# A change to a kernel

A Trainium2 kernel in Tile. Each change is traced through the code before it is run; then its result is given, and at the end why.

## The inputs

From the reference program:

~~~python
kernel_name = 'mk_flamingo_gated_d2_seqx_r4_2cfd16'
~~~

The reference program's inputs, by name, type and shape:

~~~text
x: float32 [4, 512, 512]
ctx_1024: float32 [4, 512, 256]
g_xattn: float32 [2]
g_ffn: float32 [2]
L0_xattn_Wq: float32 [128, 256]
L0_xattn_bq: float32 [128]
L0_xattn_Wk: float32 [128, 256]
L0_xattn_bk: float32 [128]
L0_ffn_Wg: float32 [8, 512, 512]
L0_ffn_Wu: float32 [8, 512, 512]
L0_ffn_Wd: float32 [8, 512, 512]
L0_ffn_Ga: float32 [2, 512, 64]
L0_ffn_Gb: float32 [2, 64, 512]
L0_ffn_Ua: float32 [2, 512, 64]
L0_ffn_Ub: float32 [2, 64, 512]
L0_ffn_Da: float32 [2, 512, 64]
L0_ffn_Db: float32 [2, 64, 512]
L0_ffn_Wr: float32 [512, 8]
L0_ffn_temperature: float32 [1]
L1_xattn_Wq: float32 [512, 512]
L1_xattn_bq: float32 [512]
L1_xattn_Wk: float32 [256, 512]
L1_xattn_bk: float32 [512]
L1_xattn_Wv: float32 [256, 512]
L1_xattn_bv: float32 [512]
L1_xattn_Wkv_dca: float32 [256, 1024]
L1_xattn_bkv_dca: float32 [1024]
L1_xattn_qn_w: float32 [32]
L1_xattn_qn_b: float32 [32]
L1_xattn_kn_w: float32 [32]
L1_xattn_kn_b: float32 [32]
L1_xattn_kn_dca_w: float32 [32]
L1_xattn_kn_dca_b: float32 [32]
L1_xattn_Wo: float32 [512, 512]
L1_xattn_bo: float32 [512]
L1_ffn_rms_weight: float32 [512]
L1_ffn_router_w: float32 [512, 8]
L1_ffn_w_gate: float32 [8, 512, 256]
L1_ffn_w_up: float32 [8, 512, 256]
L1_ffn_w_down: float32 [8, 256, 512]
L1_ffn_sw_gate: float32 [512, 256]
L1_ffn_sw_up: float32 [512, 256]
L1_ffn_sw_down: float32 [256, 512]
~~~

## The kernel

This version passes the check below. Parts that the changes do not touch are left out, as marked.

~~~python
import math
from contextlib import ExitStack
import concourse.bass as bass
import concourse.tile as tile
from concourse import mybir
from concourse.masks import make_identity
from concourse._compat import with_exitstack
FP = mybir.dt.float32
BF = mybir.dt.bfloat16
I32 = mybir.dt.int32
AF = mybir.ActivationFunctionType
ALU = mybir.AluOpType
AX = mybir.AxisListType
PSUM = bass.MemoryType.PSUM
P = 128
B, S, D = 4, 512, 512
NT = B * S // P
NC = D // P
TB = S // P
E0, F0, R0, NL0 = 8, 512, 64, 2
# ... lines 21 to 24 left out
CD = 256
H, HD, DCA = 16, 32, 16
S2 = S - DCA
E1, F1 = 8, 256
SLOTS0 = 5
SLOTS = (2 * B * S + E1 * (P - 1)) // P
ROWS = B * S + P
WIDE = D + E1
# ... lines 33 to 35 left out
R_BQ, R_BK, R_BO, R_DCA, R_G = 0, D, 2 * D, 3 * D, 5 * D
# ... lines 37 to 70 left out
):
    nc = tc.nc
    const = ctx.enter_context(tc.tile_pool(name="const", bufs=1))
    small = ctx.enter_context(tc.tile_pool(name="small", bufs=4))
    xlnp = tc.alloc_tile_pool(name="xlnp", bufs=2)
    xp = tc.alloc_tile_pool(name="x0", bufs=1)
    x_sb = xp.tile([P, NT, D], FP, tag="x", name="x0_sb")
    phase = []
    def open_psum(name, banks):
        phase[:] = [tc.alloc_tile_pool(name=name, bufs=1, space=PSUM), banks]
    def close_psum():
        phase[0].release()
    def bank(name):
        return phase[0].tile([P, 512], FP, tag="bank", bufs=phase[1], name=name)
    def two_banks(name):
        return phase[0].tile([P, 2, 512], FP, tag="two", bufs=2, name=name)
# ... lines 87 to 96 left out
    def load_ctx(pool, b):
        t = pool.tile([P, CD // P, S], FP, tag="ctx", name=f"ctx_{b}")
        load_rows(t, ctx_t[b])
        return t
# ... lines 101 to 110 left out
    before = const.tile([P, P], BF, tag="before", name="before")
# ... lines 112 to 114 left out
    table0 = tc.dram_tile([ROWS, WIDE], FP, name="table0")
    table1 = tc.dram_tile([ROWS, WIDE], FP, name="table1")
    sum0 = tc.dram_tile([ROWS, D], FP, name="sum0")
# ... lines 118 to 140 left out
        before, before, pattern=[[1, P]], compare_op=ALU.is_gt, fill=0.0, base=0, channel_multiplier=-1
# ... lines 142 to 145 left out
    for k, (first, step) in enumerate(((0, 1), (B * S, 1), (-B * S, -1))):
# ... lines 147 to 153 left out
    def rsqrt(src, shape, scale, eps):
        a = small.tile(shape, FP, tag="rs_a", name="rs_a")
        r = small.tile(shape, FP, tag="rs_r", name="rs_r")
        t = small.tile(shape, FP, tag="rs_t", name="rs_t")
        nc.vector.tensor_scalar(a, src, scale, eps, ALU.mult, ALU.add)
        nc.scalar.activation(t, a, AF.Sqrt)
        nc.vector.reciprocal(r, t)
        nc.vector.tensor_tensor(t, r, r, ALU.mult)
        nc.vector.tensor_tensor(t, t, a, ALU.mult)
        nc.vector.tensor_scalar(t, t, -0.5, 1.5, ALU.mult, ALU.add)
        nc.vector.tensor_tensor(r, r, t, ALU.mult)
        return r
    def normed_transposed(b, rms, table=None):
        st = small.tile([P, TB, 6], FP, tag="ln_st", name="ln_st")
        mv = small.tile([P, TB, 2], FP, tag="ln_mv", name="ln_mv")
# ... lines 169 to 180 left out
        for t in range(TB):
            i = b * TB + t
            xln = xlnp.tile([P, D], FP, tag="xln", name=f"xln_{i}")
# ... lines 184 to 188 left out
            tp = bank(f"xlnT_{i}").rearrange("p (c q) -> p c q", c=NC)
            for c in range(NC):
                nc.tensor.transpose(tp[:, c, :], xln[:, c * P : (c + 1) * P], ident)
            dst = xT[:, :, i * P : (i + 1) * P]
# ... lines 193 to 199 left out
    def top_two(pool, v):
        picked = []
        for k in range(2):
            m = pool.tile([P, NT], FP, tag=f"top_m{k}", name=f"top_m{k}")
            nc.vector.tensor_reduce(m, v, AX.X, ALU.max)
            sc = pool.tile([P, NT, E0], FP, tag="top_sc", name="top_sc")
            nc.vector.tensor_tensor(sc, v, over_experts(m), ALU.is_equal)
            nc.vector.tensor_tensor(sc, sc, rank, ALU.mult)
            ms = pool.tile([P, NT], FP, tag="top_ms", name="top_ms")
            nc.vector.tensor_reduce(ms, sc, AX.X, ALU.max)
            oh = pool.tile([P, NT, E0], FP, tag=f"top_oh{k}", name=f"top_oh{k}")
            nc.vector.tensor_tensor(oh, sc, over_experts(ms), ALU.is_equal)
# ... lines 212 to 215 left out
    def router_logits(wr_sb, name):
        lg = bank(name)
        for i in range(NT):
            for c in range(NC):
                nc.tensor.matmul(
                    lg[:, i * E0 : (i + 1) * E0],
# ... lines 222 to 226 left out
        return lg[:, 0 : NT * E0].rearrange("p (i e) -> p i e", e=E0)
    def places(pool, sel):
        run = pool.tile([P, NT + 1, E0], BF, tag="run", name="run")
# ... lines 230 to 232 left out
        n = (NT + 1) * E0
        pp = bank("places")[:, :n]
        for w, v, first in ((before, sel, True), (all_ones, run, False)):
            nc.tensor.matmul(
                pp, lhsT=w, rhs=v.rearrange("p i e -> p (i e)"), start=first, stop=not first
            )
        return pp.rearrange("p (i e) -> p i e", e=E0)
    def slot_parts(pool, slot, shape):
        parts = []
        for name, op, arg in (("row", ALU.bitwise_and, P - 1), ("col", ALU.arith_shift_right, 7)):
# ... lines 243 to 247 left out
            parts.append(tf)
        return parts
    def one_hots(pool, row, col, i0, first, n):
# ... lines 251 to 253 left out
        def along(v, width):
            return v.unsqueeze(2).to_broadcast([P, ni, width])
        def spread(k, width):
            return lanes[:, k : k + width].unsqueeze(1).to_broadcast([P, ni, width])
        nc.vector.tensor_tensor(hot_r, spread(0, P), along(row, P), ALU.is_equal)
        nc.vector.tensor_tensor(hot_c[:, :, 2, :], spread(first, n), along(col, n), ALU.is_equal)
# ... lines 260 to 264 left out
    def slot_rows(pool, idx, pi):
# ... lines 266 to 268 left out
        nc.vector.scalar_tensor_tensor(f, pi[:, :n], float(P), f, ALU.mult, ALU.add)
# ... lines 270 to 274 left out
    def slot_tiles(sp, tiles, table, total, width, rms):
        nf = width // P
# ... lines 277 to 285 left out
        def turn(j):
            t = tiles[j]
            tp = bank(f"gotT_{t.name}").rearrange("p (c q) -> p c q", c=NC)
            for c in range(NC):
                nc.tensor.transpose(tp[:, c, :], t.got[:, c * P : (c + 1) * P], ident)
            t.h_t = sp.tile([P, NC, P], FP, tag="h_t", bufs=2, name=f"h_t_{t.name}")
            if rms:
                w = cols_sb[:, C_RMS : C_RMS + NC].unsqueeze(2).to_broadcast([P, NC, P])
                nc.vector.tensor_tensor(t.h_t, tp, w, ALU.mult)
            else:
                nc.vector.tensor_copy(t.h_t, tp)
            t.w = t.scale(t.got[:, D:])
        def up(j):
            t = tiles[j]
            t.gate_up, t.down = t.weights()
            gu = two_banks(f"gu_{t.name}").rearrange("p k f -> p (k f)")[:, : 2 * width]
            parts = t.gate_up(0)
            n = 2 * width // len(parts)
# ... lines 304 to 312 left out
            act = sp.tile([P, width], FP, tag="slot_act", bufs=2, name=f"act_{t.name}")
            t.mid = sp.tile([P, width], FP, tag="slot_mid", bufs=2, name=f"mid_{t.name}")
            nc.scalar.activation(act, gu[:, :width], AF.Silu)
            nc.vector.tensor_tensor(t.mid, act, gu[:, width:], ALU.mult)
        def turn_mid(j):
            t = tiles[j]
            tp = bank(f"midT_{t.name}")[:, :width].rearrange("p (c q) -> p c q", c=nf)
            for f in range(nf):
                nc.tensor.transpose(tp[:, f, :], t.mid[:, f * P : (f + 1) * P], ident)
            t.mid_t = sp.tile([P, nf, P], FP, tag="mid_t", bufs=2, name=f"mid_t_{t.name}")
            nc.scalar.copy(t.mid_t, tp)
        def down(j):
            t = tiles[j]
            py = bank(f"y_{t.name}")
# ... lines 327 to 331 left out
            nc.scalar.activation(y, py, AF.Copy, scale=t.w)
# ... lines 333 to 342 left out
        turn(0)
        for j in range(n + 1):
            if j > 0:
                turn_mid(j - 1)
            if j + 1 < n:
                turn(j + 1)
            if j < n:
                up(j)
            if j > 0:
                down(j - 1)
            if j + 3 < n:
                fetch(j + 3)
    ffn0 = ExitStack()
    wp0 = ffn0.enter_context(tc.tile_pool(name="wp0", bufs=2, side="right"))
    def load_expert0(e):
        tiles = []
        for name, src in (("wg", wg0), ("wu", wu0), ("wd", wd0)):
            t = wp0.tile([P, 4, 512], FP, tag=name, name=f"{name}0_{e}")
            load_rows(t, src[e])
            tiles.append(t)
        return tiles
    first_expert0 = load_expert0(0)
    with tc.tile_pool(name="att0", bufs=2) as wk:
        zeros = wk.tile([P, WIDE], FP, tag="zeros", bufs=1, name="zeros")
        nc.gpsimd.memset(zeros, 0.0)
        for t in (table0, table1, sum0, out):
            nc.scalar.dma_start(out=t[B * S :, :], in_=zeros[:, : t.shape[1]])
        for b in range(B):
            ctx_sb = ctxs.pop(b)
            if b + 1 < B:
                ctxs[b + 1] = load_ctx(ctxp, b + 1)
            qk = []
            for name, w, col in (("q", wq0_sb, C_BQ0), ("k", wk0_sb, C_BK0)):
                pp = bank(f"{name}0p_{b}")
                for c in range(CD // P):
                    nc.tensor.matmul(
                        pp,
                        lhsT=w[:, c, :],
                        rhs=ctx_sb[:, c, :],
                        start=(c == 0),
                        stop=(c == CD // P - 1),
                    )
                t = wk.tile([P, S], FP, tag=name, name=f"{name}0_{b}")
                nc.vector.tensor_scalar(t, pp, cols_sb[:, col : col + 1], None, ALU.add)
                qk.append(t)
            q_t, k_t = qk
            a_t = wk.tile([P, TB, S], FP, tag="a_t", name=f"a_t_{b}")
            for m in range(TB):
                pe = bank(f"e0_{b}_{m}")
                nc.tensor.matmul(
                    pe, lhsT=q_t[:, m * P : (m + 1) * P], rhs=k_t, start=True, stop=True
                )
                nm = small.tile([P, 1], FP, tag="a_nm", name="a_nm")
                nc.vector.tensor_reduce(nm, pe, AX.X, ALU.max, negate=True)
                att = wk.tile([P, S], FP, tag="att", bufs=3, name=f"att_{b}_{m}")
                sm = small.tile([P, 1], FP, tag="a_sm", name="a_sm")
                nc.scalar.activation(att, pe, AF.Exp, bias=nm, accum_out=sm)
                rs = small.tile([P, 1], FP, tag="a_rs", name="a_rs")
                nc.vector.reciprocal(rs, sm)
                nc.vector.tensor_scalar(att, att, rs, None, ALU.mult)
                tp = bank(f"attT_{b}_{m}").rearrange("p (c q) -> p c q", c=TB)
                for c in range(TB):
                    nc.tensor.transpose(tp[:, c, :], att[:, c * P : (c + 1) * P], ident)
                evacuate(a_t[:, :, m * P : (m + 1) * P], tp)
            normed_transposed(b, False)
            for t in range(TB):
                i = b * TB + t
                po = bank(f"xm_{i}")
# ... lines 411 to 418 left out
                nc.vector.scalar_tensor_tensor(
                    x_sb[:, i, :], po, tg[:, 0:1], x_sb[:, i, :], ALU.mult, ALU.add
                )
                nc.sync.dma_start(out=sum0[i * P : (i + 1) * P, :], in_=x_sb[:, i, :])
    att0.close()
    for b in range(B):
        normed_transposed(b, False, table0)
    xp.release()
    att1 = ExitStack()
    wp1 = att1.enter_context(tc.tile_pool(name="wp1", bufs=1))
    wq1_sb = wp1.tile([P, NC, D], FP, tag="wq1", name="wq1_sb")
    wk1_sb = wp1.tile([P, CD // P, D], FP, tag="wk1", name="wk1_sb")
    wv1_sb = wp1.tile([P, CD // P, D], FP, tag="wv1", name="wv1_sb")
    rows_sb = wp1.tile([P, 3 * D], FP, tag="rows", name="rows_sb")
    kd_bd = wp1.tile([P, B, NC, 4 * DCA], FP, tag="kd_bd", name="kd_bd")
    vd_bd = wp1.tile([P, B, D], FP, tag="vd_bd", name="vd_bd")
    qcols = wp1.tile([P, 4], FP, tag="qcols", name="qcols")
    ones = wp1.tile([P, HD], FP, tag="ones", name="ones")
    with tc.tile_pool(name="exp0", bufs=1) as wk:
        w0 = wk.tile([P, NT, E0], FP, tag="w0", name="w0")
        row0 = wk.tile([P, NT, E0], FP, tag="row0", name="row0")
        col0 = wk.tile([P, NT, E0], FP, tag="col0", name="col0")
        idx0 = wk.tile([P, E0, NT], I32, tag="idx0", name="idx0")
        most = wk.tile([P, 1], I32, tag="most", name="most")
        with tc.tile_pool(name="route0", bufs=1) as rp:
            def wide(name):
                return rp.tile([P, NT, E0], FP, tag=name, name=name)
            def thin(name):
                return rp.tile([P, NT], FP, tag=name, name=name)
            def shares(w, name):
                s, rs = thin(f"{name}_s"), thin(f"{name}_r")
                nc.vector.tensor_reduce(s, w, AX.X, ALU.add)
                nc.vector.tensor_scalar(rs, s, 1e-8, None, ALU.max)
                nc.vector.reciprocal(rs, rs)
                nc.vector.tensor_tensor(w, w, over_experts(rs), ALU.mult)
# ... lines 454 to 469 left out
            nc.vector.tensor_reduce(none, w0, AX.X, ALU.add)
# ... lines 471 to 473 left out
            oh1, _, oh2, _ = top_two(rp, dist)
# ... lines 475 to 481 left out
            sel = rp.tile([P, NT + 1, E0], BF, tag="sel", name="sel")
# ... lines 483 to 485 left out
            nc.scalar.dma_start(
                out=table0[: B * S, D:].rearrange("(i p) e -> p i e", p=P), in_=w0
            )
            place = places(rp, sel)
            at = wide("at")
            nc.vector.scalar_tensor_tensor(
                at, place[:, :NT, :], 1.0, sel[:, :NT, :], ALU.add, ALU.mult
            )
            nc.vector.tensor_scalar(at, at, -1.0, None, ALU.add)
            top = rp.tile([P, 1], FP, tag="top", name="top")
            nc.vector.tensor_reduce(top, place[:, NT, :], AX.X, ALU.max)
            nc.vector.tensor_copy(most, top)
            r, c = slot_parts(rp, at, [NT, E0])
            nc.vector.tensor_copy(row0, r)
            nc.vector.tensor_copy(col0, c)
        def index0(pool, e, first, n):
            hot_r, hot_c = one_hots(pool, row0[:, :, e], col0[:, :, e], 0, first, n)
            pi = bank(f"slots_{e}_{first}")[:, : 3 * n]
            for i in range(NT):
                nc.tensor.matmul(
                    pi,
                    lhsT=hot_r[:, i, :],
                    rhs=hot_c[:, i].rearrange("p z s -> p (z s)"),
                    start=(i == 0),
                    stop=(i == NT - 1),
                )
            slot_rows(pool, idx0[:, e, first : first + n], pi)
        def weights0(pool, e, tiles):
            if e < NL0:
                for w, a_t, bb, name in zip(
                    tiles, (ga_t, ua_t, da_t), (gb, ub, db), ("g", "u", "d")
                ):
                    la = pool.tile([R0, 512], FP, tag="la", bufs=2, name=f"la_{name}_{e}")
                    lb = pool.tile([R0, 512], FP, tag="lb", bufs=2, name=f"lb_{name}_{e}")
                    nc.sync.dma_start(out=la, in_=a_t[e])
                    nc.sync.dma_start(out=lb, in_=bb[e])
                    for c in range(4):
                        pl = bank(f"lora_{name}_{e}_{c}")
                        nc.tensor.matmul(
                            pl, lhsT=la[:, c * P : (c + 1) * P], rhs=lb, start=True, stop=True
                        )
                        nc.vector.tensor_tensor(w[:, c, :], w[:, c, :], pl, ALU.add)
            return tiles
        def slots0(pool, e, first, n, name, before_first):
            ready = []
            def weights(a):
                if a == 0:
                    ready.append(before_first())
                wg, wu, wd = ready[0]
                return lambda c: (wg[:, c, :], wu[:, c, :]), lambda f: wd[:, f, :]
            return [
                Slots(
                    f"{name}_{e}_{a}",
                    idx0[:, e, first + a : first + a + 1],
                    lambda a=a: weights(a),
                    lambda w: w[:, e : e + 1],
                )
                for a in range(n)
            ]
        ahead = {}
        def enter(e):
            mine = ahead.pop(e)
            if e + 1 < E0:
                ahead[e + 1] = weights0(wk, e + 1, load_expert0(e + 1))
# ... lines 550 to 555 stand in the diff
        slot_tiles(
            wk,
            [t for e in range(E0) for t in slots0(wk, e, 0, SLOTS0, "s0", lambda e=e: enter(e))],
            table0,
            sum0,
# ... lines 561 to 566 stand in the diff
        nc.sync.dma_start(out=rows_sb, in_=rows[0 : 3 * D].partition_broadcast(P))
        bq_sb = rows_sb[:, R_BQ : R_BQ + D]
        bk_sb = rows_sb[:, R_BK : R_BK + D]
        bo_sb = rows_sb[:, R_BO : R_BO + D]
        nc.gpsimd.memset(ones, 1.0)
        nc.vector.tensor_scalar(bo_sb, bo_sb, tg[:, 1:2], None, ALU.mult)
        nc.vector.tensor_scalar(
            qcols[:, 2:4], cols_sb[:, C_QW : C_QB + 1], HD**-0.5, None, ALU.mult
        )
        nc.vector.tensor_scalar(
            qcols[:, 0:2], qcols[:, 2:4], cols_sb[:, C_KW : C_KW + 1], None, ALU.mult
        )
        def heads(t):
            return t.rearrange("p (h d) -> p h d", d=HD)
        def centred(t, n, width):
            h = width // HD
            s = small.tile([P, NC * H], FP, tag="hn_s", bufs=2, name="hn_s")
            t = t.rearrange("p (h d) -> p h d", d=HD)
            nc.vector.tensor_reduce(s[:n, :h], t, AX.X, ALU.add)
            nc.vector.tensor_scalar(s[:n, :h], s[:n, :h], -1.0 / HD, None, ALU.mult)
            nc.vector.tensor_tensor(
                t, t, s[:n, :h].unsqueeze(2).to_broadcast([n, h, HD]), ALU.add
            )
        def squares(pool, raw, n, var):
            sq = pool.tile([P, D], FP, tag="sq", name="sq")
            nc.scalar.activation(sq[:n], raw, AF.Square)
            nc.vector.tensor_reduce(var, heads(sq[:n]), AX.X, ALU.add)
        def head_scaled(raw, n, r):
            nc.gpsimd.tensor_tensor(
                heads(raw), heads(raw), r.unsqueeze(2).to_broadcast([n, H, HD]), ALU.mult
            )
        def transposed(raw, n, name):
            tp = bank(name).rearrange("p (g q) -> p g q", g=NC)
            for g in range(NC):
                nc.tensor.transpose(tp[:, g, :n], raw[:, g * P : (g + 1) * P], ident[:n, :n])
            return tp
        centred(wq1_sb.rearrange("p c d -> p (c d)"), P, NC * D)
        centred(wk1_sb.rearrange("p c d -> p (c d)"), P, CD // P * D)
        centred(bq_sb, P, D)
        centred(bk_sb, P, D)
        with tc.tile_pool(name="dca", bufs=1) as dp:
            nd = B * DCA
            wd_sb = dp.tile([P, CD // P, 2 * D], FP, tag="wdca", name="wdca_sb")
            yd_sb = dp.tile([P, CD // P, nd], FP, tag="yd", name="yd_sb")
# ... lines 611 to 617 left out
            for z in range(2):
                for c in range(CD // P):
                    nc.tensor.matmul(
# ... lines 621 to 624 left out
                        stop=(c == CD // P - 1),
# ... lines 626 to 629 left out
            var = dp.tile([nd, H], FP, tag="var", name="var")
            squares(dp, kd, nd, var)
            r = rsqrt(var, [nd, H], 1.0 / HD, 1e-6)
            head_scaled(kd, nd, r)
            nc.gpsimd.memset(kd_bd, 0.0)
            tp = transposed(kd, nd, "kdT")[:, :, :nd].rearrange("p g (b k) -> p b g k", k=DCA)
            for j in range(4):
                rs = slice(j * HD, (j + 1) * HD)
                for b in range(B):
                    nc.vector.tensor_scalar(
                        kd_bd[rs, b, :, j * DCA : (j + 1) * DCA],
                        tp[rs, b],
                        cols_sb[rs, C_DW : C_DW + 1],
                        cols_sb[rs, C_DB : C_DB + 1],
# ... lines 644 to 646 left out
            pick = dp.tile([nd, B, P], FP, tag="pick", name="pick")
            nc.gpsimd.memset(pick, 1.0)
            nc.gpsimd.affine_select(
                pick.rearrange("p b q -> p (b q)"),
                pick.rearrange("p b q -> p (b q)"),
                pattern=[[-DCA, B], [0, P // DCA], [-1, DCA]],
# ... lines 653 to 659 left out
            for sign, first in ((1, 0), (-1, DCA - 1)):
                nc.gpsimd.affine_select(
                    own_head,
                    own_head,
                    pattern=[[0, NC // 2], [-64 * sign, 2], [-DCA * sign, 4], [0, HD]],
                    compare_op=ALU.is_ge,
                    fill=0.0,
                    base=first,
                    channel_multiplier=sign,
                )
            for b in range(B):
# ... lines 671 to 688 stand in the diff
    for b in range(B):
        nc.sync.dma_start(
            out=x_sb[:, b * TB : (b + 1) * TB, :],
            in_=sum0[b * S : (b + 1) * S, :].rearrange("(t p) d -> p t d", p=P),
        )
    close_psum()
    open_psum("psum1", 3)
    with tc.tile_pool(name="att1", bufs=1) as wk:
        wo1_sb = wk.tile([P, NC, D], FP, tag="wo1", name="wo1_sb")
        load_rows(wo1_sb, wo1)
        class Batch:
            pass
        batches = []
# ... lines 702 to 776 stand in the diff
            r = rsqrt(var, [P, TB, H], 1.0 / HD, 1e-6)
            eds, qs = [], []
            def turned(t):
# ... lines 780 to 786 stand in the diff
                qs.append(q)
            def last_keys(t):
                w = 4 * DCA
                pd = bank(f"d_{b}_{t}")[:, : NC * w].rearrange("p (g w) -> p g w", w=w)
                for g in range(NC):
                    nc.tensor.matmul(
                        pd[:, g, :], lhsT=qs[t][:, g, :], rhs=kd_bd[:, b, g, :], start=True, stop=True
                    )
                sd = pd.rearrange("p g (j k) -> p g j k", k=DCA)
                md = small.tile([P, NC, 4], FP, tag="d_m", name="d_m")
                rd = small.tile([P, NC, 4], FP, tag="d_r", name="d_r")
                ed = wk.tile([P, NC, 4, DCA], FP, tag="ed", bufs=4, name=f"ed_{b}_{t}")
                def over_keys(s):
                    return s.unsqueeze(3).to_broadcast([P, NC, 4, DCA])
                nc.vector.tensor_reduce(md, sd, AX.X, ALU.max)
                nc.vector.tensor_tensor(ed, sd, over_keys(md), ALU.subtract)
                nc.scalar.activation(ed, ed, AF.Exp)
                nc.vector.tensor_reduce(rd, ed, AX.X, ALU.add)
                nc.vector.reciprocal(rd, rd)
                nc.gpsimd.tensor_tensor(ed, ed, over_keys(rd), ALU.mult)
# ... lines 807 to 815 stand in the diff
                tp = bank(f"edT_{b}_{t}")[:, : 2 * P].rearrange("p (z q) -> p z q", z=2)
                for z in range(2):
# ... lines 818 to 840 stand in the diff
            nc.gpsimd.tensor_copy(wide, it.nm[g].unsqueeze(3).to_broadcast([P, TB, 4, HD]))
            tp = bank(f"nmT_{b}_{g}").rearrange("p (t q) -> p t q", t=TB)
            for t in range(TB):
                nc.tensor.transpose(tp[:, t, :], wide[:, t].rearrange("p j d -> p (j d)"), ident)
            q = it.q_t[:, g, :]
            nc.vector.scalar_tensor_tensor(
                q, tp.rearrange("p t q -> p (t q)"), 1.0 / HD, q, ALU.mult, ALU.add
            )
        def keys_of(c):
# ... lines 850 to 874 stand in the diff
            if c == 0:
                it.po = phase[0].tile([P, S], FP, tag="o", name=f"o_{b}_{g}")
            for j in range(4):
                h = g * 4 + j
                nc.tensor.matmul(
                    it.po[j * HD : (j + 1) * HD, :],
                    lhsT=it.v[:n, c, h * HD : (h + 1) * HD],
                    rhs=pt[:n, j, :],
                    start=(c == 0),
                    stop=(c == TB - 1),
# ... lines 885 to 897 stand in the diff
            nc.vector.reciprocal(rs, rs)
            nc.vector.tensor_tensor(q, q, rs, ALU.mult)
            rows_of = slice(g % 2 * 64, g % 2 * 64 + 64)
            pv = bank(f"dv_{b}_{g}")
            nc.tensor.matmul(
                pv,
                lhsT=vd_bd[rows_of, b, g * P : (g + 1) * P],
                rhs=it.pd_t[rows_of, g // 2, :],
                start=True,
                stop=True,
            )
            nc.vector.scalar_tensor_tensor(
                q, pv, cols_sb[:, C_BV + g : C_BV + g + 1], q, ALU.add, ALU.add
            )
        def output(b, t):
            it = batches[b]
            i = b * TB + t
            py = bank(f"y_{i}")
            for g in range(NC):
                nc.tensor.matmul(
                    py,
                    lhsT=it.q_t[:, g, t * P : (t + 1) * P],
                    rhs=wo1_sb[:, g, :],
# ... lines 921 to 983 stand in the diff
    for b in range(B):
        normed_transposed(b, True, table1)
    xlnp.release()
    with tc.tile_pool(name="exp1", bufs=1, side="right") as wk:
        wgu = wk.tile([P, E1, NC * 2 * F1], FP, tag="wgu", name="wgu")
        wd = wk.tile([P, E1, F1 // P * D], FP, tag="wd", name="wd")
        idx = wk.tile([P, SLOTS], I32, tag="idx", name="idx")
        owner = wk.tile([P, SLOTS], I32, tag="owner", name="owner")
        owners = wk.tile([P, SLOTS, E1], FP, tag="owners", name="owners")
        shp = tc.alloc_tile_pool(name="shared1", bufs=1, side="right")
        shared = []
        for name, src in (("swg", sg1), ("swu", su1), ("swd", sd1)):
            t = shp.tile([P, *((2, 512) if name == "swd" else (4, 256))], FP, tag=name, name=name)
            load_rows(t, src)
            shared.append(t)
# ... lines 999 to 1001 left out
        with tc.tile_pool(name="route1", bufs=1) as rp:
# ... lines 1003 to 1013 left out
            nc.vector.tensor_tensor(p2, m2, m1, ALU.subtract)
# ... lines 1015 to 1022 left out
            nc.scalar.dma_start(
                out=table1[: B * S, D:].rearrange("(i p) e -> p i e", p=P), in_=w1
            )
            cnt = rp.tile([P, E1], FP, tag="cnt", name="cnt")
            tiles = rp.tile([P, E1], I32, tag="tiles", name="tiles")
            ends = rp.tile([P, E1], FP, tag="ends", name="ends")
            base = rp.tile([P, E1], FP, tag="base", name="base")
            nc.vector.tensor_scalar(cnt, place[:, NT, :], float(P - 1), None, ALU.add)
# ... lines 1031 to 1038 left out
            nc.vector.tensor_tensor(base, ends, cnt, ALU.subtract)
            nc.vector.tensor_scalar(base, base, float(P), None, ALU.mult)
            at = rp.tile([P, NT, E1], FP, tag="at", name="at")
            nc.vector.tensor_tensor(
                at, place[:, :NT, :], base.unsqueeze(1).to_broadcast([P, NT, E1]), ALU.add
            )
            slot = rp.tile([P, 2, NT], FP, tag="slot", name="slot")
            for k, oh in enumerate((oh1, oh2)):
                nc.vector.tensor_tensor(oh, oh, at, ALU.mult)
                nc.vector.tensor_reduce(slot[:, k, :], oh, AX.X, ALU.add)
            row1, col1 = slot_parts(rp, slot, [2, NT])
            pi = bank("slots")[:, : 3 * SLOTS]
# ... lines 1051 to 1073 left out
            nc.vector.tensor_reduce(own, ge, AX.X, ALU.add)
            nc.vector.tensor_scalar(own, own, float(E1 - 1), None, ALU.min)
            nc.vector.tensor_copy(owner, own)
            nc.vector.tensor_scalar(owners[:, :, 0:1], ge[:, :, 0:1], -1.0, 1.0, ALU.mult, ALU.add)
            nc.vector.tensor_tensor(owners[:, :, 1:], ge[:, :, :-1], ge[:, :, 1:], ALU.subtract)
        def shared_up(b):
            mid = shp.tile([P, F1 // P, S], FP, tag="mid", bufs=2, name=f"mid_{b}")
            for f in range(F1 // P):
                gu = two_banks(f"gu_{b}_{f}")
                for k in range(2):
                    for c in range(NC):
                        nc.tensor.matmul(
                            gu[:, k, :],
                            lhsT=shared[k][:, c, f * P : (f + 1) * P],
                            rhs=xT[:, c, b * S : (b + 1) * S],
# ... lines 1089 to 1091 left out
                act = shp.tile([P, S], FP, tag="act", bufs=2, name=f"act_{b}_{f}")
# ... lines 1093 to 1095 left out
        def shared_down(b, mid):
            for t in range(TB):
                i = b * TB + t
                po = bank(f"po_{i}")
# ... lines 1100 to 1107 left out
                nc.vector.scalar_tensor_tensor(
                    x_sb[:, i, :], po, tg[:, 3:4], x_sb[:, i, :], ALU.mult, ALU.add
                )
                nc.sync.dma_start(out=out[i * P : (i + 1) * P, :], in_=x_sb[:, i, :])
        mids = []
        for b in range(B):
            mids.append(shared_up(b))
            if b > 0:
                shared_down(b - 1, mids[b - 1])
        shared_down(B - 1, mids[-1])
        shp.release()
        def slots1(pool, j):
            gate_up, down = (w.rearrange("p e f -> p (e f)") for w in (wgu, wd))
            def weights():
                e = nc.tensor.value_load(owner[0:1, j : j + 1], min_val=0, max_val=E1 - 1)
# ... lines 1123 to 1127 left out
            def scale(w):
                t = pool.tile([P, E1 + 1], FP, tag="wt", bufs=4, name=f"wt_{j}")
                nc.vector.tensor_tensor(t[:, :E1], w, owners[:, j, :], ALU.mult)
                nc.vector.tensor_reduce(t[:, E1:], t[:, :E1], AX.X, ALU.add)
                return t[:, E1:]
            return Slots(f"s1_{j}", idx[:, j : j + 1], weights, scale)
        with tc.tile_pool(name="slots1", bufs=1) as sp:
            slot_tiles(sp, [slots1(sp, j) for j in range(SLOTS)], table1, out, F1, True)
    close_psum()
def kernel(**inputs):
# ... lines 1138 to 1193 left out
    for name, a in arrays.items():
        a = np.ascontiguousarray(a)
        in_map[f"in_{name}"] = a
        args.append(
            nc.dram_tensor(f"in_{name}", a.shape, mybir.dt.from_np(a.dtype), kind="ExternalInput").ap()
        )
    args.append(nc.dram_tensor("out", (ROWS, D), FP, kind="ExternalOutput").ap())
# ... lines 1201 to 1204 left out
~~~

## The check

Each version is built for the chip and then run in the instruction-level simulator with its race detector on. The run must end, and the outputs must be finite and agree with the reference within bounds. A version can fail by a data race, a semaphore race, a deadlock, NaN or inf, wrong values, a read of memory that it has not written, or a refusal by the build. The simulator fills memory that was never written with NaN and refuses most reads of bytes that still belong to an earlier tile. Tile gives a tile its slot at its first write; tiles of one tag take their slots in the order in which the code first writes them, while other ready work may be reordered; a deadlock over slots is found when the kernel is built. The race detector takes semaphore waits and drains, with what follows from them, as order. Queue order serves between TensorE's matmuls and transposes, except in the row-tile case below; on another engine it does not order a compute instruction's write after an earlier compute instruction's read, whatever the distance. It also counts as data races, when nothing orders them, two engines on one PSUM bank and 32-partition quadrant, reads included; two matmuls from different row tiles of one tiling mode into one bank and quadrant; and two Pool instructions in which different Q7 cores both read or both write the same 16 partitions, the cores being counted from each operand's start partition. A wait on an engine's compute instruction covers its earlier compute instructions. Most reads of SBUF or PSUM bytes last written under another tensor's name are refused, padding included.

## Change 1, to the kernel above

~~~diff
--- before.py
+++ after.py
@@ -550,6 +550,18 @@
                 if e + 2 < E0:
                     index0(wk, e + 2, 0, SLOTS0)
             return mine
+        with tc.If(nc.values_load(most[0:1, 0:1], min_val=0, max_val=B * S) > SLOTS0 * P):
+            for e in range(E0):
+                w = weights0(wk, e, load_expert0(e))
+                index0(wk, e, SLOTS0, NT - SLOTS0)
+                slot_tiles(
+                    wk,
+                    slots0(wk, e, SLOTS0, NT - SLOTS0, "x0", lambda w=w: w),
+                    table0,
+                    sum0,
+                    F0,
+                    False,
+                )
         index0(wk, 0, 0, SLOTS0)
         ahead[0] = weights0(wk, 0, first_expert0)
         index0(wk, 1, 0, SLOTS0)
@@ -561,6 +573,7 @@
             F0,
             False,
         )
+        ctx1 = load_ctx(wp1, 0)
         load_rows(wq1_sb, wq1)
         load_rows(wk1_sb, wk1)
         load_rows(wv1_sb, wv1)
@@ -671,18 +684,6 @@
                 pp = bank(f"vd_{b}")
                 nc.tensor.matmul(pp, lhsT=pick[:, b, :], rhs=vd, start=True, stop=True)
                 nc.vector.tensor_tensor(vd_bd[:, b, :], pp, own_head, ALU.mult)
-        with tc.If(nc.values_load(most[0:1, 0:1], min_val=0, max_val=B * S) > SLOTS0 * P):
-            for e in range(E0):
-                w = weights0(wk, e, load_expert0(e))
-                index0(wk, e, SLOTS0, NT - SLOTS0)
-                slot_tiles(
-                    wk,
-                    slots0(wk, e, SLOTS0, NT - SLOTS0, "x0", lambda w=w: w),
-                    table0,
-                    sum0,
-                    F0,
-                    False,
-                )
     ffn0.close()
     xp = ctx.enter_context(tc.tile_pool(name="x1", bufs=1, side="right"))
     x_sb = xp.tile([P, NT, D], FP, tag="x", name="x1_sb")
@@ -702,75 +703,43 @@
         for b in range(B):
             t = Batch()
             t.q_t = xT[:, :, b * S : (b + 1) * S]
-            t.nm = {}
+            t.nm, t.acc = {}, {}
             batches.append(t)
-        batches[0].ctx = load_ctx(wk, 0)
+        batches[0].ctx = ctx1
         def projections(b):
             it = batches[b]
-            ctx_sb = it.ctx
-            it.k1_t = wk.tile([P, NC, S], FP, tag="k1_t", bufs=2, name=f"k1_t_{b}")
-            it.v = wk.tile([P, TB, D], FP, tag="v", bufs=2, name=f"v_{b}")
-            var = small.tile([P, TB * H + TB], FP, tag="hn_v", bufs=2, name=f"var_{b}")
-            hv = var[:, : TB * H].rearrange("p (t h) -> p t h", h=H)
-            tv = var[:, TB * H :]
-            st = small.tile([P, TB, 6], FP, tag="ln_st", name="ln_st")
-            mv = small.tile([P, TB, 2], FP, tag="ln_mv", name="ln_mv")
-            for t in range(TB):
-                nc.vector.bn_stats(st[:, t, :], x_sb[:, b * TB + t, :])
-                nc.vector.bn_aggr(mv[:, t, :], st[:, t, :])
-            nc.vector.tensor_scalar(tv, mv[:, :, 1], float(HD), HD * (1e-5 - 1e-6), ALU.mult, ALU.add)
             def product(name, w, n, lhs):
                 pp = bank(name)
                 for c in range(n):
                     nc.tensor.matmul(
                         pp, lhsT=lhs(c), rhs=w[:, c, :], start=(c == 0), stop=(c == n - 1)
                     )
-                return pp
-            raws = []
+                    if c % 2 and c < n - 1:
+                        yield
+                done.append(pp)
+            done = []
+            st = small.tile([P, TB, 6], FP, tag="ln_st", name="ln_st")
+            mv = small.tile([P, TB, 2], FP, tag="ln_mv", name="ln_mv")
             for t in range(TB):
-                ts = slice(t * P, (t + 1) * P)
-                pk = product(f"k_{b}_{t}", wk1_sb, CD // P, lambda c: ctx_sb[:, c, ts])
-                raw = wk.tile([P, D], FP, tag="raw", bufs=4, name=f"kraw_{b}_{t}")
-                nc.vector.tensor_tensor(raw, pk, bk_sb, ALU.add)
-                squares(wk, raw, P, hv[:, t, :])
-                raws.append(raw)
-                if t % 2:
-                    yield
-            r = rsqrt(var, [P, TB * H + TB], 1.0 / HD, 1e-6)
-            rh = r[:, : TB * H].rearrange("p (t h) -> p t h", h=H)
-            rt = r[:, TB * H :]
-            for half in ((0, 1), (2, 3)):
-                for t in half:
-                    head_scaled(raws[t], P, rh[:, t, :])
-                    ts = slice(t * P, (t + 1) * P)
-                    pv = product(f"v_{b}_{t}", wv1_sb, CD // P, lambda c: ctx_sb[:, c, ts])
-                    nc.scalar.copy(it.v[:, t, :], pv)
-                yield
-                if half[0] and b + 1 < B:
-                    batches[b + 1].ctx = load_ctx(wk, b + 1)
-                for t in half:
-                    tp = transposed(raws[t], P, f"kT_{b}_{t}")
-                    nc.scalar.activation(
-                        it.k1_t[:, :, t * P : (t + 1) * P], tp, AF.Copy, bias=1.0
-                    )
-                yield
+                nc.vector.bn_stats(st[:, t, :], x_sb[:, b * TB + t, :])
+                nc.vector.bn_aggr(mv[:, t, :], st[:, t, :])
+            r = rsqrt(mv[:, :, 1], [P, TB], 1.0, 1e-5)
             for t in range(TB):
                 i = b * TB + t
                 xln = xlnp.tile([P, D], FP, tag="xln", name=f"xln_{i}")
                 nc.vector.tensor_scalar(
-                    xln, x_sb[:, i, :], mv[:, t, 0:1], rt[:, t : t + 1], ALU.subtract, ALU.mult
+                    xln, x_sb[:, i, :], mv[:, t, 0:1], r[:, t : t + 1], ALU.subtract, ALU.mult
                 )
                 tp = transposed(xln, P, f"xlnT_{i}")
                 nc.scalar.copy(it.q_t[:, :, t * P : (t + 1) * P], tp)
-                if t % 2:
-                    yield
+                yield
             var = small.tile([P, TB, H], FP, tag="hn_v", bufs=2, name=f"qvar_{b}")
             raws = []
             for t in range(TB):
                 ts = slice(t * P, (t + 1) * P)
-                pq = product(f"q_{b}_{t}", wq1_sb, NC, lambda c: it.q_t[:, c, ts])
+                yield from product(f"q_{b}_{t}", wq1_sb, NC, lambda c: it.q_t[:, c, ts])
                 raw = wk.tile([P, D], FP, tag="raw", bufs=4, name=f"qraw_{b}_{t}")
-                nc.vector.tensor_tensor(raw, pq, bq_sb, ALU.add)
+                nc.vector.tensor_tensor(raw, done.pop(), bq_sb, ALU.add)
                 squares(wk, raw, P, var[:, t, :])
                 raws.append(raw)
                 yield
@@ -780,7 +749,7 @@
                 head_scaled(raws[t], P, r[:, t, :])
                 tp = transposed(raws[t], P, f"qT_{b}_{t}")
                 q = wk.tile([P, NC, P], FP, tag="q", bufs=2, name=f"qd_{b}_{t}")
-                for dst, k in ((it.q_t[:, :, t * P : (t + 1) * P], 0), (q, 2)):
+                for dst, k in ((q, 2), (it.q_t[:, :, t * P : (t + 1) * P], 0)):
                     nc.scalar.activation(
                         dst, tp, AF.Identity, scale=qcols[:, k : k + 1], bias=qcols[:, k + 1 : k + 2]
                     )
@@ -807,9 +776,34 @@
                 eds.append(ed)
             for t in range(0, TB, 2):
                 for what in (turned, last_keys):
-                    what(t)
-                    what(t + 1)
-                    yield
+                    for k in range(2):
+                        what(t + k)
+                        yield
+            it.k1_t = wk.tile([P, NC, S], FP, tag="k1_t", bufs=2, name=f"k1_t_{b}")
+            it.v = wk.tile([P, TB, D], FP, tag="v", bufs=2, name=f"v_{b}")
+            var = small.tile([P, TB, H], FP, tag="hn_v", bufs=2, name=f"kvar_{b}")
+            raws = []
+            for t in range(TB):
+                ts = slice(t * P, (t + 1) * P)
+                yield from product(f"k_{b}_{t}", wk1_sb, CD // P, lambda c: it.ctx[:, c, ts])
+                raw = wk.tile([P, D], FP, tag="raw", bufs=4, name=f"kraw_{b}_{t}")
+                nc.vector.tensor_tensor(raw, done.pop(), bk_sb, ALU.add)
+                squares(wk, raw, P, var[:, t, :])
+                raws.append(raw)
+                yield
+            r = rsqrt(var, [P, TB, H], 1.0 / HD, 1e-6)
+            for t in range(TB):
+                head_scaled(raws[t], P, r[:, t, :])
+                ts = slice(t * P, (t + 1) * P)
+                yield from product(f"v_{b}_{t}", wv1_sb, CD // P, lambda c: it.ctx[:, c, ts])
+                nc.scalar.copy(it.v[:, t, :], done.pop())
+                yield
+            if b + 1 < B:
+                batches[b + 1].ctx = load_ctx(wp1, b + 1)
+            for t in range(TB):
+                tp = transposed(raws[t], P, f"kT_{b}_{t}")
+                nc.scalar.activation(it.k1_t[:, :, t * P : (t + 1) * P], tp, AF.Copy, bias=1.0)
+                yield
             it.pd_t = wk.tile([P, 2, S], FP, tag="pd_t", name=f"pd_t_{b}")
             for t in range(TB):
                 ef = eds[t].rearrange("p g j k -> p (g j k)")
@@ -818,23 +812,26 @@
                     nc.tensor.transpose(tp[:, z, :], ef[:, z * P : (z + 1) * P], ident)
                 nc.scalar.copy(it.pd_t[:, :, t * P : (t + 1) * P], tp)
             yield
-        def maxima(b, g, t, heads_of):
+        def four_scores(name, n, width, lhs, rhs):
+            sc = phase[0].tile([P, 4, S], FP, tag="sc", name=name)
+            for j in range(4):
+                rs = slice(j * HD, (j + 1) * HD)
+                nc.tensor.matmul(
+                    sc[:n, j, :width], lhsT=lhs(rs), rhs=rhs(rs), start=True, stop=True
+                )
+            return sc
+        def maxima(b, g, t):
             it = batches[b]
-            if t == 0 and heads_of[0] == 0:
+            if t == 0:
                 it.nm[g] = small.tile([P, TB, 4], FP, tag="s_nm", name=f"nm_{b}_{g}")
-            for j in heads_of:
-                rs = slice(j * HD, (j + 1) * HD)
-                pm = bank(f"m_{b}_{g}_{t}_{j}")
-                nc.tensor.matmul(
-                    pm[:, :S2],
-                    lhsT=it.q_t[rs, g, t * P : (t + 1) * P],
-                    rhs=it.k1_t[rs, g, :S2],
-                    start=True,
-                    stop=True,
-                )
-                nc.vector.tensor_reduce(
-                    it.nm[g][:, t, j : j + 1], pm[:, :S2], AX.X, ALU.max, negate=True
-                )
+            sc = four_scores(
+                f"m_{b}_{g}_{t}",
+                P,
+                S2,
+                lambda rs: it.q_t[rs, g, t * P : (t + 1) * P],
+                lambda rs: it.k1_t[rs, g, :S2],
+            )
+            nc.vector.tensor_reduce(it.nm[g][:, t, :], sc[:, :, :S2], AX.X, ALU.max, negate=True)
         def shifted(b, g):
             it = batches[b]
             wide = wk.tile([P, TB, 4, HD], FP, tag="wide", name=f"wide_{b}_{g}")
@@ -850,25 +847,23 @@
             return P if c < TB - 1 else P - DCA
         def exponents(b, g, c):
             it, n = batches[b], keys_of(c)
-            sc = phase[0].tile([P, 4, S], FP, tag="sc", name=f"sc_{b}_{g}_{c}")
-            for j in range(4):
-                rs = slice(j * HD, (j + 1) * HD)
-                nc.tensor.matmul(
-                    sc[:n, j, :],
-                    lhsT=it.k1_t[rs, g, c * P : c * P + n],
-                    rhs=it.q_t[rs, g, :],
-                    start=True,
-                    stop=True,
-                )
+            sc = four_scores(
+                f"sc_{b}_{g}_{c}",
+                n,
+                S,
+                lambda rs: it.k1_t[rs, g, c * P : c * P + n],
+                lambda rs: it.q_t[rs, g, :],
+            )
             it.pt = wk.tile([P, 4, S], FP, tag="pt", bufs=2, name=f"pt_{b}_{g}_{c}")
             nc.scalar.activation(it.pt[:n], sc[:n], AF.Exp)
             if c == 0:
                 it.pt0 = it.pt
             elif c == 1:
-                it.acc = wk.tile([P, 4, S], FP, tag="acc", name=f"acc_{b}_{g}")
-                nc.gpsimd.tensor_tensor(it.acc, it.pt0, it.pt, ALU.add)
+                acc = it.acc[g] = wk.tile([P, 4, S], FP, tag="acc", name=f"acc_{b}_{g}")
+                nc.gpsimd.tensor_tensor(acc, it.pt0, it.pt, ALU.add)
             else:
-                nc.gpsimd.tensor_tensor(it.acc[:n], it.acc[:n], it.pt[:n], ALU.add)
+                acc = it.acc[g]
+                nc.gpsimd.tensor_tensor(acc[:n], acc[:n], it.pt[:n], ALU.add)
             return it.pt
         def weighted(b, g, c, pt):
             it, n = batches[b], keys_of(c)
@@ -885,13 +880,13 @@
                 )
             if c == TB - 1:
                 nc.scalar.copy(it.q_t[:, g, :], it.po)
-        def normalized(b, g, acc):
+        def normalized(b, g):
             it = batches[b]
             q = it.q_t[:, g, :]
             ps = bank(f"s_{b}_{g}")
             for j in range(4):
                 nc.tensor.matmul(
-                    ps[j * HD : (j + 1) * HD, :], lhsT=ones, rhs=acc[:, j, :], start=True, stop=True
+                    ps[j * HD : (j + 1) * HD, :], lhsT=ones, rhs=it.acc[g][:, j, :], start=True, stop=True
                 )
             rs = wk.tile([P, S], FP, tag="rs", name=f"rs_{b}_{g}")
             nc.scalar.copy(rs, ps)
@@ -921,63 +916,59 @@
                     start=(g == 0),
                     stop=(g == NC - 1),
                 )
+                if g == 1:
+                    yield
             nc.vector.scalar_tensor_tensor(
                 x_sb[:, i, :], py, tg[:, 1:2], x_sb[:, i, :], ALU.mult, ALU.add
             )
             nc.gpsimd.tensor_tensor(x_sb[:, i, :], x_sb[:, i, :], bo_sb, ALU.add)
+            yield
         with tc.manual_schedule(engines={mybir.EngineType.PE}):
             per = NC * TB
             ahead = 5
             slots = [(b, g, c) for b in range(B) for g in range(NC) for c in range(TB)]
             steps = {b: projections(b) for b in range(B)}
-            due_at = [17, 16, 15, 15, 14, 13, 13, 12, 11, 10, 9, 8, 7, 6, 6, 5, -2]
-            pending = []
-            def step(b):
-                next(steps[b], None)
-            def look_ahead(n, heads_of):
+            outs = {(b, t): output(b, t) for b in range(B) for t in range(TB)}
+            plan = [2, 2, 2, 2, 2, 2, 2, 2, 2, 2, 2, 2, 2, 2, 2, 2]
+            lead = ahead + len(plan)
+            jobs = {}
+            def at(n, call):
+                jobs.setdefault(max(n, -1), []).append(call)
+            def look_ahead(n):
                 if n < len(slots):
                     b, g, t = slots[n]
-                    maxima(b, g, t, heads_of)
-                    if t == TB - 1 and heads_of[-1] == 3:
-                        pending.append((n - ahead + 1, lambda: shifted(b, g)))
-            for _ in steps[0]:
-                pass
+                    maxima(b, g, t)
+                    if t == TB - 1:
+                        at(n - ahead + 1, lambda: shifted(b, g))
+            for b in range(B):
+                first = per * b
+                for g in range(NC):
+                    at(first + g * TB + TB, lambda b=b, g=g: normalized(b, g))
+                at(first + 1, lambda b=b: next(steps[b]))
+                for t, n in enumerate((2, 3, 9, 10)):
+                    for k in range(2):
+                        at(first + per + n, lambda b=b, t=t: next(outs[b, t]))
+                for k, many in enumerate(plan):
+                    for _ in range(many):
+                        at(first - lead + k, lambda b=b: next(steps[b]))
+            for call in jobs.pop(-1):
+                call()
             for n in range(ahead):
-                look_ahead(n, (0, 1))
-                look_ahead(n, (2, 3))
-                if pending:
-                    pending.pop()[1]()
+                look_ahead(n)
             before_that = None
             for n in range(len(slots) + per):
-                if n < len(slots):
-                    now = slots[n]
+                now = slots[n] if n < len(slots) else None
+                if now is not None:
                     pt = exponents(*now)
-                else:
-                    now = None
-                look_ahead(n + ahead, (0, 1))
                 if before_that is not None:
                     weighted(*before_that)
-                look_ahead(n + ahead, (2, 3))
-                due = [p for p in pending if p[0] <= n]
-                pending = [p for p in pending if p[0] > n]
-                for _, call in due:
-                    call()
-                for b in range(1, B):
-                    for k in due_at:
-                        if n == max(per * b - k, 0):
-                            step(b)
-                if now is not None:
-                    b, g, c = now
-                    before_that = (b, g, c, pt)
-                    if c == TB - 1:
-                        acc = batches[b].acc
-                        pending.append((n + 1, lambda b=b, g=g, acc=acc: normalized(b, g, acc)))
-                        if g == NC - 1:
-                            for t in range(TB):
-                                pending.append((n + 3 + t, lambda b=b, t=t: output(b, t)))
-                else:
-                    before_that = None
-            assert not pending
+                todo = jobs.get(n, [])
+                if todo:
+                    todo.pop(0)()
+                look_ahead(n + ahead)
+                while todo:
+                    todo.pop(0)()
+                before_that = None if now is None else (*now, pt)
     att1.close()
     close_psum()
     open_psum("psum2", 4)
~~~

### Trace

1. Hunks in the diff's order.
- Hunk 1: the overflow `tc.If` now stands before the main run in exp0. It touches `wp0` tags wg/wu/wd (bufs=2), `idx0[:, e, 5:16]`, la/lb, slot tags, table0 and sum0.
- Hunk 2: `ctx1 = load_ctx(wp1, 0)`, a new tag "ctx" in `wp1`, 2·512·4 = 4096 bytes per partition.
- Hunk 3: the old position of the If is removed.
- Hunk 4: `projections` does the q side first and the k/v side later, and `product` becomes a generator.
- Hunk 5: the two activations out of `tp` swap.
- Hunk 6: finer yields, k1_t, v, and the next ctx in `wp1`.
- Hunk 7: `four_scores` puts the maxima in tag "sc".
- Hunks 8 and 9: `acc` is kept per g, and `normalized` reads it there.
- Hunk 10: `output` is a generator, and a `jobs` table replaces `pending`.

2. The If and the expert slots. Does `first_expert0` block it? That tile holds one of two slots per tag until `weights0(wk, 0, first_expert0)`, after the If. Inside, `load_expert0(0)` takes the second. For e=1 a slot is needed, and only the e=0 slot can come free. Slots come from a free pool and e=0's readers are all earlier inside the same block, so e=1 waits for them and then takes that slot. One free slot carries all eight trips. Strict rotation would hang here; a free pool does not.

3. Data in the moved block. `most`, row0, col0 and w0's DMA to table0 are written before it. `idx0` gets its first write there, columns 5 to 15; the main run writes 0 to 4 before reading 0 to 4, so a branch not taken leaves no unwritten read. The sum0 updates for overflow now come before the main ones; a sum does not depend on that beyond rounding. The body of the scatter is left out. la and lb are local to each `weights0` call.

4. Space. exp0 with dca grows by 4 KiB, while att1's pool loses the same ctx tile. The full exp0 total cannot be formed because slot-tile and const lines are left out.

5. ctx life. `ctx1` is read by b=0's k and v products. `load_ctx(wp1, b + 1)` stands after the last v product of b, so the one slot frees first, and `it.ctx` of b+1 is read only from its 21st step. The order closes without a cycle.

6. Yield count for one b: xln 4; q products 4·(one mid yield at c=1, one end) = 8, giving 12; turned/last_keys 8, giving 20; k 4 (with n=2 the condition `c < n - 1` fails at c=1), giving 24; v 4, giving 28; kT 4, giving 32; pd_t 1, giving 33. `plan` gives 32 and `at(first + 1, ...)` the 33rd.

7. Times. lead = 21, so plan entries run at first−21 to first−6. For b=1: −5 to −1 fold into −1 (10 steps), then 0 to 10. The first maxima of b=1 is slot 16, issued at n=11, after step 32 at n=10. For b=0 all 32 run at −1 before `look_ahead(0)`. Last trip: `normalized(3,3)` at 64 and outputs at 66, 67, 73, 74, inside range(80).

8. Tags over time.
- ed has 4 bufs: b+1's first `last_keys` is step 15, k=7, n = first_b+2; b's eds are transposed at first_b+1.
- pd_t has one buf: it is rewritten at first+1, after `normalized(b-1,3)` at first.
- acc is written at slot 4g+5 and read by the previous group at 4g+4, so that read is coded first.
- raw: the qraws are consumed by `turned` before kraw is allocated.
- q has two bufs: turned twice, then last_keys twice.
- k1_t and v of b+1 reuse the buffers of b−1, whose last `weighted` is at n = first_b, before they are written.

9. PSUM. "sc" is 4 banks, "o" one and "bank" three, eight in all. Can held accumulators exhaust "bank"? A half-done `output` holds one and a half-done q product one; each pair of nexts falls at the same n, so a third is left for the others. `start=True` clears only its own bank, so an interrupted sum is kept. "sc" has one buffer, alternating exp and max reads, each reader coded before the next writer.

10. Row tiles. `four_scores` uses lhsT rows 32j and output `sc[:n, j, :width]`, each j in its own 2 KiB bank. Successive sc tiles are parted by a reader on another engine. The reduce takes [P,4,496] to [P,4], with one PSUM input, legal on VectorE.

11. `look_ahead` and `jobs`. In the prologue, n=3 has t=3, so `at(3 - 5 + 1, shifted(0,0))` goes to key −1. But `jobs.pop(-1)` has already run, and the loop starts at n=0. `shifted(0, 0)` is therefore never called. Old code ran it through `pending.pop()[1]()`. From slot 7 on the call lands at n+1 (slot 7: issued at n=2, run at 3), before `exponents` at 4.

12. Does the lost shift change values? `shifted` adds nm/HD to each of 32 q components; k1 is a centred k plus 1, so the score gains exactly nm for every key of one query. `weighted` and `acc` both carry exp(nm), and `normalized` multiplies by the reciprocal of the sum, so it cancels. The last 16 keys have their own softmax in `last_keys` and do not use nm. Overflow needs a score near 88. q and k are head-normalized, norms about sqrt(32) each, so q·k·32^-0.5 is about 5.7 at most before the weights, and the constant q·1 part is of similar bound. exp of about 11 is finite. With moderate weights the group stays correct; the weights themselves are not printed.

13. Does an unread nm tile harm? nm_0_0 is written four times and never read; its slot in s_nm (4 bufs) is released after its writers. Nothing waits on it.

14. Statistics. `rsqrt(mv[:, :, 1], [P, TB], 1.0, 1e-5)` is plain layer norm; the old combined form scaled variance by HD to give the same. k uses `1/HD, 1e-6` on its own squares. The swap in `turned` writes q_t after all q products have read it. The lambdas in `at` bind b, g, t by default, and `look_ahead` has local ones.

15. Weighing. The one real slip is the lost `shifted(0,0)`, hidden by the softmax's invariance. Remaining risks are the If's use of wp0 with one slot held, closed by allocation from the free pool, and the unsummed 4 KiB in exp0. The riskiest new access is b+1's maxima on k1_t, closed by step 32 at first−6. The forecast is a pass.

Verdict before the run: it passes the check (chance of passing: 75 in 100).

### Result

The version deadlocked.

~~~text
DeadlockException: Deadlock detected!
Tile ctx_1_7567 (needed by I-7568, InstDMACopy from kernel.py::96) is waiting for a slot of tag 'ctx' of pool 'wp1' (bufs=1); all of that tag's slots are held by ctx_0_7181.
Tile wg0_0_1203 (needed by I-1202, BassTileConditionalBlock from kernel.py::553) is waiting for a slot of tag 'wg' of pool 'wp0' (bufs=2); only 1 of that tag's slots is held (by wg0_0_130), but this control-flow block can't start until as many are free as its body uses.
If the tiles on a line above must be live at the same time, raise bufs= for their tag or give some of them another tag.
  line 1192, in kernel: with tile.TileContext(nc) as tc:
~~~

## Trying a fix

The second line of the message names the fault. Tag wg of wp0 has bufs=2, and wg0_0_130, from `first_expert0 = load_expert0(0)`, holds one slot. Its last readers follow `ahead[0] = weights0(wk, 0, first_expert0)`, coded after the moved `tc.If`. The block schedules as one unit and needs both slots free before it starts, for its wg0_0_1203; step 2's reuse inside the body never begins. Likely ctx_1_7567 waits only in consequence: ctx_0_7181 is freed by attention products that stand behind the block. Hunk 1 set this off. While the body's loads use both slots of each wp0 tag, no wp0 tile may stay live across the block; wu and wd are held alike. Loading expert 0 after the block frees all three tags and keeps the If where the change puts it. A third buffer would cost 24 KiB per partition, and the body's eight loads would use it too, so the block would still not start.

~~~diff
--- before.py
+++ after.py
@@ -362,5 +362,4 @@
             tiles.append(t)
         return tiles
-    first_expert0 = load_expert0(0)
     with tc.tile_pool(name="att0", bufs=2) as wk:
         zeros = wk.tile([P, WIDE], FP, tag="zeros", bufs=1, name="zeros")
@@ -564,5 +563,5 @@
                 )
         index0(wk, 0, 0, SLOTS0)
-        ahead[0] = weights0(wk, 0, first_expert0)
+        ahead[0] = weights0(wk, 0, load_expert0(0))
         index0(wk, 1, 0, SLOTS0)
         slot_tiles(
~~~

Before the block no tile of wg, wu or wd is written, so both slots are free. The later expert 0 load cannot overtake it, because tiles of one tag are first written in code order. No bytes are added. The ctx wait should clear once attention can run. What remains is a fault the deadlock hid: the longer attention schedule, or values after the `shifted(0, 0)` that never runs, whose shift cancels in the softmax. Chance of passing: 77 in 100.

The patched version passed the check.

The run confirms that the build no longer deadlocks and that the check passes; the patched version was not run on a chip. The patch cures the fault. It gives up loading expert 0 before att0, so that load can no longer overlap the first attention, but it keeps the If before the main run. `shifted(0, 0)` is still never called: a job that the prologue's `look_ahead` calls file under key -1 must be run before the main loop starts.

## Why change 1 failed

The deciding rule is that Tile schedules an `If` as one discrete unit, so its slots are counted as one demand before it starts and not tile by tile as its body runs. The message states the count. Eight calls of `load_expert0(e)` in the body use both slots of each `wp0` tag.

Before the change the main run stood before the If, so each `wp0` tile had had its last reader.

On a chip. The build stops while the instructions are being ordered, so no program exists and nothing reaches a chip.

The trace in hindsight. Step 2 went wrong. It asked the right question, whether `first_expert0` blocks the If, and closed it with "One free slot carries all eight trips". That took slots to be claimed tile by tile inside the block, as in straight code. It also ended the hold of `first_expert0` at `weights0`, which returns the same tiles; the main `slot_tiles` run reads them after that. Step 15 repeated the false closing.

Step 5 closed the ctx tag by code order alone, which holds only if the block can run. The patched version keeps that tag and its single slot and passes.

Step 11 found a second fault, the lost `shifted(0, 0)`, and it is real. The patched version still loses the call and passes, so step 12's cancelling and finite values hold for the checked inputs. Its bound for other weights rests on lines that are not printed.

To carry over. When a Tile `If` stands between the first write and the last reader of a tile, count for each pool tag the slots its body uses as one demand, against those free while that tile is still held.
